# A change to a kernel

A Trainium2 kernel in raw Bass. Each change is traced through the code before it is run; then its result is given, and at the end why.

## The inputs

From the reference program:

~~~python
kernel_name = 'mk_recurrent_d2_jaxref_r8_8f3f67'
~~~

The reference program's inputs, by name, type and shape:

~~~text
L0_attn_w: float32 [4, 512, 128]
L0_attn_Wq: float32 [128, 128]
L0_attn_Wk: float32 [128, 128]
L0_attn_Wv: float32 [128, 128]
L0_attn_Wr: float32 [128, 128]
L0_attn_u_bias: float32 [16, 8]
L0_attn_v_bias: float32 [16, 8]
L0_ffn_w_gate: int32 [384, 128]
L0_ffn_w_up: int32 [384, 128]
L0_ffn_w_down: int32 [128, 384]
L1_attn_Wqkv: float32 [384, 128]
L1_attn_bqkv: float32 [384]
L1_attn_Wproj: float32 [128, 128]
L1_attn_bproj: float32 [128]
L1_ffn_Wr: float32 [128, 8]
L1_ffn_Wi: float32 [8, 128, 128]
L1_ffn_Wo: float32 [8, 128, 128]
~~~

## The kernel

This version passes the check below. Parts that the changes do not touch are left out, as marked.

~~~python
from contextlib import ExitStack
import numpy as np
import concourse.bass as bass
from concourse import mybir
from concourse.alu_op_type import AluOpType as ALU
ACT = mybir.ActivationFunctionType
AX = mybir.AxisListType
F32 = mybir.dt.float32
BF16 = mybir.dt.bfloat16
F16 = mybir.dt.float16
I32 = mybir.dt.int32
P = 128
NB, L, D = 4, 512, 128
H, DH = 16, 8
TPB = L // P
T = NB * TPB
HID = 384
E_CNT, TOPK = 8, 2
SCALE = 1.0 / float(np.sqrt(np.float32(DH)))
DEQ = 1.0 / 127.0
EPS = 1e-5
BIG = 1e30
# ... lines 23 to 28 stand in the diff
CHUNKS = RAWC // L
AHEAD = 4
BD_RING = 3
GROUP = 2
T_LAG = 2
VS = 32
OW = 2 * (DH + 1)
WQ, WV, WK, WG, WU, WD, WI, WP, WQKV = 0, 1, 2, 3, 6, 9, 12, 20, 21
# ... lines 37 to 40 left out
def tables():
# ... lines 42 to 47 left out
    place = np.zeros((D, 2 * L), np.float32)
# ... lines 49 to 67 left out
def build(nc, w, Wq, Wk, Wv, Wr, u_bias, v_bias, w_gate, w_up, w_down,
          Wqkv, bqkv, Wproj, bproj, Wr1, Wi, Wo, c_small, c_place, out):
    ctx = ExitStack()
    with ctx:
        def sb(name, shape, dt=F32):
# ... lines 73 to 80 stand in the diff
        windows = nc.dram_tensor("windows", (AHEAD, P, RAWC), F32, kind="Internal").ap()
        x = sb("x", [P, T, D])
        eps_col = sb("eps_col", [P, 1])
        exp_try = sb("exp_try", [P, 1])
        xn = sb("xn", [P, T, D])
        xnT = sb("xnT", [P, NB * L])
        stats = sb("stats", [P, T, 6])
        mean_var = sb("mean_var", [P, T, 2])
        rstd = sb("rstd", [P, T])
        w_nat = sb("w_nat", [P, WBLOCKS, D])
        w_int = sb("w_int", [P, 9, D], I32)
        wT_all = sb("wT", [P, D + WBLOCKS * D + E_CNT])
        wrT = wT_all[:, 0:D]
        wT = wT_all[:, D:]
        qkv_st = sb("qkv_st", [P, TPB, QKVR])
        gated = sb("gated", [P, 4 * D])
        wr_nat = qkv_st[:, :, :].rearrange("p t c -> p (t c)")[:, E_CNT * D:E_CNT * D + D]
        small = sb("small", [P, P + E_CNT * E_CNT + OW])
        ident = small[:, 0:P]
        tri = small[:, P:P + E_CNT * E_CNT]
        pick = small[:, P + E_CNT * E_CNT:]
        ub_col = sb("ub_col", [P, 1])
        vb_col = sb("vb_col", [P, 1])
        b_row = sb("b_row", [P, QKVR + D])
# ... lines 105 to 117 stand in the diff
            n = int(np.prod(shape))
            names = "abcd"[:len(shape)]
            return work[:, at:at + n].rearrange(f"p ({' '.join(names)}) -> p {' '.join(names)}",
                                                **dict(zip(names, shape)))
# ... lines 122 to 127 stand in the diff
                    turned_w_room]
        bd = [a.rearrange("p (i n) -> p i n", i=TPB) for a in bd_rooms]
        s_sb = area(2 * RAWC, 4, L)
        probT = arena[:, 0:2 * TPB * L].rearrange("p (a c n) -> p a c n", a=2, c=TPB)
        o_sb = arena[:, 2 * TPB * L:2 * TPB * L + 2 * L].rearrange("p (a n) -> p a n", a=2)
        bank = [ctx.enter_context(nc.psum_tensor(f"bank{i}", [P, 2, 512], F32)) for i in range(4)]
        def B(i):
            return bank[i // 2][:, i % 2, :]
        in_x = [sem(f"in_x{i}") for i in range(2)]
        in_wr, in_place, in_w0, in_wint, in_w1, in_small, in_bias, in_b1 = (
            sem(n) for n in ("in_wr", "in_place", "in_w0", "in_wint", "in_w1", "in_small", "in_bias", "in_b1"))
        block = ctx.enter_context(nc.Block())
        S = {}
        def s_(name):
# ... lines 142 to 164 stand in the diff
        outr = out.rearrange("b (i p) c -> p (b i) c", p=P)
        TURNS = 6
        turn_bank = (0, 1, 6, 4, 0, 1)
        def turn_blocks(k):
# ... lines 169 to 184 stand in the diff
            return B(4 + g % 2)
        act_chunks = [0]
        for g in range(PAIRS * CHUNKS):
            act_chunks.append(act_chunks[-1] + by_act(g))
        def after_raw_out(eng, g):
            if by_act(g):
                eng.wait_ge(S["raw_act"], act_chunks[g + 1])
            else:
                eng.wait_ge(S["raw_dve"], g + 1 - act_chunks[g + 1])
# ... lines 194 to 210 left out
        Q_AT = {(0, 2): 1, (7, 0): 2, (14, 0): 3}
        V_AT = {(1, 0): 1, (9, 0): 2, (12, 2): 3}
        K_AT = {(3, 0): 1, (11, 0): 2, (17, 0): 3}
        NORM_AT = {4: 2, 11: 3}
        def earlier(n, i, by):
            return divmod(TPB * n + i - by, TPB)
# ... lines 217 to 268 left out
        BIASES = QKVR + D
        bias_room = w_int[:, :, :].rearrange("p a n -> p (a n)").bitcast(BF16)
        bias_split = [bias_room[:, k * BIASES:(k + 1) * BIASES] for k in range(SPLITS)]
        bias_rows = bias_room[:, SPLITS * BIASES:(SPLITS + 1) * BIASES]
        ones_rows = bias_room[:, (SPLITS + 1) * BIASES:(SPLITS + 1) * BIASES + P]
        @block.sync
        def _(sp):
            sp.dma_start(x[:, 0:TPB, :], xr[:, 0:TPB, :]).then_inc(in_x[0], 16)
            sp.dma_start(wr_nat, Wr).then_inc(in_wr, 16)
# ... lines 278 to 285 left out
            sp.dma_start(wT[:, WBLOCKS * D:], Wr1).then_inc(in_w1, 16)
            sp.dma_start(w_nat[:, WI:WI + E_CNT, :], Wi.rearrange("e d h -> d e h")).then_inc(in_w1, 16)
            sp.dma_start(x[:, TPB:T, :], xr[:, TPB:T, :]).then_inc(in_x[1], 16)
            def store_rp(k, lo, hi):
                for s in range(SLOTS):
                    sp.dma_start(rp_parts[s, :, lo:hi].rearrange("d h n -> h d n"),
                                 rp_split[lo * DH:hi * DH, s % SPLITS, :]).then_inc(rp_out[k], 16)
            def load_rp(k, lo, hi):
                sp.wait_ge(rp_out[min(k, 1)], 16 * SLOTS)
                for r in range(SPLITS):
                    rows = slice(r * SPLITS * DH, (r + 1) * SPLITS * DH)
# ... lines 297 to 330 stand in the diff
                if n >= AHEAD:
                    sp.wait_ge(window_in[(n - AHEAD) % BD_RING][half], 16 * ((n - AHEAD) // BD_RING + 1))
                cols = slice(half * RAWC // 2, (half + 1) * RAWC // 2)
                sp.dma_start(windows[n % AHEAD, :, cols], raw_sb[:, n % 2, cols]).then_inc(window_out[n % 2][half], 16)
# ... lines 335 to 349 left out
                    load_half(n, half)
            sp.wait_ge(S["rp_split"], 2)
# ... lines 352 to 374 stand in the diff
            def load_l1():
                for parity in range(2):
                    for half in range(2):
                        sp.wait_ge(window_out[parity][half], 16 * PAIRS // 2)
                sp.wait_ge(S["spilled"], 16 * (NB - 1))
                sp.dma_start(l1[:, 0:NB - 1].rearrange("p n i c -> p (n i c)"),
                             l1_rows.rearrange("p t c -> p (t c)")).then_inc(S["l1_in"], 16)
            for n in range(PAIRS):
                b, at = l1_step(n)
# ... lines 384 to 398 stand in the diff
                    load_half(n + 2, 1)
                if n + AHEAD < PAIRS:
                    store_half(n + AHEAD, 0)
                if n + 3 < PAIRS:
# ... lines 403 to 410 stand in the diff
                sp.dma_start(group(outr, i), group(x, i)).then_inc(S["stored"], 16)
            sp.wait_ge(S["stored"], 16 * TPB)
        @block.gpsimd
# ... lines 414 to 420 stand in the diff
            def done(ins):
                order[0] += 1
# ... lines 423 to 425 left out
            def one_columns(half):
                pool.wait_ge(S["v_zero"], 3 * half + 1)
                for odd in range(2):
                    at = odd * (DH + 1) + DH
                    pool.memset(v_ext[:, half, :, odd::2, at:at + 1], 1.0).then_inc(S["v_zero"], 1)
            one_columns(0)
# ... lines 432 to 437 stand in the diff
            def normed_0(b, i):
                t = TPB * b + i
                pool.wait_ge(S["offset_0"], 1)
                pool.tensor_scalar(xn[:, t, :], x[:, t, :], rstd[:, t:t + 1], offset[:, t:t + 1],
                                   ALU.mult, ALU.add).then_inc(S["xn_ready"], 1)
            pool.wait_ge(in_b1, 32)
            pool.wait_ge(S["init"], 3)
            pool.wait_ge(S["cast"], 3)
            zero = ones_rows
            done(pool.memset(bias_rows, 0.0))
            done(pool.memset(zero, 0.0))
            for k in range(SPLITS):
                zeros = zero[:, 0:1].to_broadcast([P, BIASES])
                done(pool.tensor_tensor(bias_split[k], b_row[:, :], zeros, ALU.add))
                if k < SPLITS - 1:
                    done(pool.tensor_tensor(b_row[:, :], b_row[:, :], bias_split[k], ALU.subtract))
                row = slice(32 * k, 32 * k + 1)
                done(pool.tensor_tensor(bias_rows[row, :], bias_split[k][row, :], zeros[row, :], ALU.add))
            pool.memset(ones_rows, 1.0).then_inc(S["bias_rows"], 1)
            def spread_values(b):
                pool.wait_ge(S["v_out"], b + 1)
                if b >= 2:
                    pool.wait_ge(S["pvd"], (b - 1) * H)
                for odd in range(2):
                    at = odd * (DH + 1)
                    pool.tensor_copy(v_ext[:, b % 2, :, odd::2, at:at + DH],
                                     o_all[:, TPB * b:TPB * b + TPB, odd::2, 0:DH]).then_inc(S["v_ext"], 1)
# ... lines 465 to 469 left out
            def shift(U):
                pool.wait_ge(S["summed"], U + 1)
                pool.tensor_scalar(s_sb[:, U % 4, :], s_sb[:, U % 4, :], -1.0, s_max[:, U % 8:U % 8 + 1],
                                   ALU.mult, ALU.add).then_inc(S["shifted"], 1)
            def heads(a):
                return a.rearrange("p t (h d) -> p t h d", h=H)
            def gate_over(b, lo, hi):
# ... lines 477 to 480 left out
                pool.tensor_tensor(f, f, batch(o_all, b)[:, lo:hi, :, 0:DH], ALU.mult).then_inc(S["gate_over"], 1)
            def normed(b, i):
                t = TPB * b + i
                pool.wait_ge(S["offset"], b + 1)
                pool.tensor_scalar(xn[:, t, :], x[:, t, :], rstd[:, t:t + 1], offset[:, t:t + 1],
                                   ALU.mult, ALU.add).then_inc(S["xn2"], 1)
            def expert_sum(b, i):
# ... lines 488 to 493 left out
                pool.tensor_tensor(moe[:, k, :], moe[:, k, :], tmp[:, 0:D], ALU.add).then_inc(S["moe_part"], 1)
            def old_dots(p):
                if p == IN_HEADS:
                    pool.wait_ge(S["l1_in"], 16)
                if p >= len(dot_rooms):
                    pool.wait_ge(S["dots_sum"], p - len(dot_rooms) + 1)
                old_product(pool, p).then_inc(S["dots_old"], 1)
            for n in range(PAIRS):
                b, at = l1_step(n)
                for i in range(TPB):
# ... lines 504 to 507 left out
                        normed_0(NORM_AT[n], i)
                    if earlier(n, i, 6) in TURN_AT:
# ... lines 510 to 516 stand in the diff
                    if n == H and i == 0:
                        pool.wait_ge(S["v_zero"], 6)
# ... lines 519 to 523 left out
                    if (at, i) in ((11, 2), (13, 0), (14, 2)) or ((at, i) == (15, 2) and n < PAIRS - 1):
                        expert_sum(b, {11: 0, 13: 1, 14: 2, 15: 3}[at])
            for p in range(IN_HEADS, OLD):
                if p == UNDER_NORM:
                    pool.wait_ge(S["xn3_v"], 2)
# ... lines 529 to 531 left out
        def _(act):
            act.dma_start(small[:, :], c_small).then_inc(in_small, 16)
            act.dma_start(place, c_place).then_inc(in_place, 16)
            act.dma_start(vb_col[:, :], v_bias.rearrange("h (d o) -> (h d) o", o=1)).then_inc(in_bias, 16)
            act.dma_start(ub_col[:, :], u_bias.rearrange("h (d o) -> (h d) o", o=1)).then_inc(in_bias, 16)
            def deviations_0(lo, hi):
                act.wait_ge(S["aggr"], hi)
                act.activation(rstd[:, lo:hi], mean_var[:, lo:hi, 1], ACT.Sqrt, bias=eps_col[:, 0:1]).then_inc(S["sd"], 1)
            def xnT_out(b, src):
                act.wait_ge(S["turned_a"], b + 2)
                act.activation(xnT_room(b), src, ACT.Copy).then_inc(S["evac_a"], 1)
            def x_high(b):
# ... lines 544 to 556 stand in the diff
                act.wait_ge(S["rest"], m + 1)
                act.activation(parts_room(m)[:, 1, :], rest_room(m), ACT.Copy).then_inc(S["part2"], 1)
            def v_out(b):
                act.wait_ge(S["vt"], b + 1)
                act.activation(batch(o_all, b)[:, :, :, 0:DH],
                               B(7).rearrange("p (t h d) -> p t h d", t=TPB, h=H), ACT.Copy).then_inc(S["v_out"], 1)
            act.wait_ge(S["turned_a"], 1)
            act.activation(wT_all[:, 0:L], B(0), ACT.Copy).then_inc(S["evac_a"], 1)
            act.dma_start(w_int[:, 0:3, :], w_gate.rearrange("(k p) c -> p k c", p=P)).then_inc(in_wint, 16)
            act.dma_start(w_int[:, 3:6, :], w_up.rearrange("(k p) c -> p k c", p=P)).then_inc(in_wint, 16)
            act.dma_start(w_int[:, 6:9, :], w_down.rearrange("d (k h) -> d k h", k=3)).then_inc(in_wint, 16)
            act.wait_ge(S["init"], 3)
            deviations_0(0, TPB)
            for k in range(2):
                act.wait_ge(S["rp_done"], k + 1)
                act.activation(rp_split[:, 0, k * L:(k + 1) * L], B(5 + k), ACT.Copy).then_inc(S["rp_high"], 1)
            xnT_out(0, B(1))
            for k in range(2):
                act.wait_ge(S["rp_rest"], k + 1)
# ... lines 576 to 586 stand in the diff
            act.wait_ge(S["evac_w"], 2)
            act.activation(w16, wT[:, WG * D:(WG + 6) * D], ACT.Copy).then_inc(S["w16"], 1)
            v_out(0)
            x_high(0)
            def gate_tanh(j):
                act.wait_ge(S["gu"], j + 1)
                if j == 0:
                    act.wait_ge(S["bias_rows"], 1)
# ... lines 595 to 603 left out
            def raw_out(g):
                act.wait_ge(S["raw_done"], g + 1)
# ... lines 606 to 609 left out
                act.activation(raw_spot(g), raw_bank(g), ACT.Copy).then_inc(S["raw_act"], 1)
# ... lines 611 to 630 left out
            def deviations(b):
                act.wait_ge(S["x2_ready"], b + 1)
                act.activation(batch(rstd, b), batch(mean_var, b)[:, :, 1], ACT.Sqrt,
                               bias=eps_col[:, 0:1]).then_inc(S["sd2"], 1)
# ... lines 635 to 654 left out
            def moe_tanh(b):
                if b < NB - 1:
                    act.wait_ge(S["moe_part"], TPB * b + TPB)
                    src = batch(moe, b)
                else:
                    act.wait_ge(S["late_sum"], TPB)
                    src = B(SUM3).rearrange("p (t c) -> p t c", t=TPB)
                act.activation(th_moe(b), src, ACT.Tanh, scale=0.5).then_inc(S["gth"], 1)
            for n in range(PAIRS):
                for i in range(TPB):
                    U = TPB * n + i
# ... lines 666 to 677 left out
                    if earlier(n, i, 1) in TURN_AT:
                        xnT_out(TURN_AT[earlier(n, i, 1)], B(7))
                    if earlier(n, i, 4) in TURN_AT:
                        x_high(TURN_AT[earlier(n, i, 4)])
# ... lines 682 to 698 stand in the diff
                    if at == 5 and i == 0:
                        xn_out(b, B(7))
# ... lines 701 to 706 left out
                    if U >= T_LAG:
# ... lines 708 to 715 left out
            for i in range(2):
                t = TPB * last + i
                act.wait_ge(S["offset"], NB)
                act.activation(xn[:, t, :], x[:, t, :], ACT.Identity, scale=rstd[:, t:t + 1],
                               bias=offset[:, t:t + 1]).then_inc(S["xn3_a"], 1)
# ... lines 721 to 723 left out
            for half in range(2):
                act.wait_ge(window_out[1][half], 16 * PAIRS // 2)
            for i in range(TPB):
                act.wait_ge(S["qkvd"], TPB * last + i + 1)
                act.activation(l1[:, last, i, :], B(QKV3[i])[:, 0:3 * D], ACT.Copy).then_inc(S["qkvb"], 1)
# ... lines 729 to 744 left out
            def attnT_out(i):
                act.wait_ge(S["attnT"], i + 1)
                act.activation(attnT[:, i * L:(i + 1) * L], B(TURN3[i % 2]), ACT.Copy).then_inc(S["attnTs"], 1)
# ... lines 748 to 752 left out
        def _(dve):
            c = [0]
            def link(ins):
                c[0] += 1
                ins.then_inc(S["qk"], 1)
                dve.wait_ge(S["qk"], c[0])
            def spreads_0(lo, hi):
                dve.wait_ge(in_x[lo > 0], 16)
                for t in range(lo, hi):
                    dve.bn_stats(stats[:, t, :], x[:, t, :]).then_inc(S["dve_self"], 1)
                for t in range(lo, hi):
# ... lines 764 to 769 stand in the diff
                dve.tensor_scalar(xn[:, t, :], x[:, t, :], mean_var[:, t, 0:1], rstd[:, t:t + 1],
                                  ALU.subtract, ALU.mult).then_inc(S["xn_ready"], 1)
            for k in range(2):
# ... lines 773 to 790 stand in the diff
                ins.then_inc(S["rest"], 1)
            def part3(m):
                dve.wait_ge(S["part2"], m + 1)
                dve.tensor_tensor(parts_room(m)[:, 2, :], rest_room(m), parts_room(m)[:, 1, :], ALU.subtract)\
# ... lines 795 to 805 stand in the diff
                dve.tensor_copy(wT[:, WG * D + k * L:WG * D + k * L + n], B(turn_bank[k])[:, 0:n]).then_inc(S["evac_w2"], 1)
            def hidden_gate(j):
                dve.wait_ge(S["th"], j + 1)
                dve.scalar_tensor_tensor(out=hg, in0=th, scalar=1.0, in1=B(7),
                                         op0=ALU.add, op1=ALU.mult).then_inc(S["hg"], 1)
            def hidden_up(j):
                dve.wait_ge(S["up"], j + 1)
                dve.wait_ge(S["hg"], j + 1)
                dve.tensor_tensor(hidden[:, j % 3, :], B(7), hg, ALU.mult).then_inc(S["hT"], 1)
            def ffn_out(b):
                dve.wait_ge(S["th2"], b + 1)
                dve.scalar_tensor_tensor(out=ffn[:, 4 * b:4 * b + 4, :].rearrange("p t c -> p (t c)"), in0=th,
                                         scalar=1.0, in1=B(7), op0=ALU.add, op1=ALU.mult).then_inc(S["ffn_ready"], 1)
            def raw_out(g):
                n, c = divmod(g, CHUNKS)
                dve.wait_ge(S["raw_done"], g + 1)
# ... lines 822 to 824 left out
                dve.tensor_copy(raw_spot(g), raw_bank(g)).then_inc(S["raw_dve"], 1)
# ... lines 826 to 830 left out
            dve.wait_ge(S["sd"], 2)
            link(dve.reciprocal(rstd[:, TPB:T], rstd[:, TPB:T]))
            dve.scalar_tensor_tensor(out=offset[:, TPB:T], in0=mean_var[:, TPB:T, 0], scalar=-1.0, in1=rstd[:, TPB:T],
                                     op0=ALU.mult, op1=ALU.mult).then_inc(S["offset_0"], 1)
# ... lines 835 to 910 left out
            def experts(b, i, src):
# ... lines 912 to 916 left out
                for e in range(1, MOE_DVE):
                    ins = dve.scalar_tensor_tensor(out=m, in0=src[:, e * D:(e + 1) * D], scalar=gate[:, i, e:e + 1], in1=m,
# ... lines 919 to 922 left out
            def moe_gate(b):
                dve.wait_ge(S["gth"], b + 1)
                m = batch(moe, b)
                dve.scalar_tensor_tensor(out=m, in0=th_moe(b), scalar=1.0,
                                         in1=m if b < NB - 1 else B(SUM3).rearrange("p (t c) -> p t c", t=TPB),
                                         op0=ALU.add, op1=ALU.mult)\
                    .then_inc(S["moe_gated"], 1)
            def old_sums(p):
                n, m = divmod(p, NB - 1)
                if p < IN_HEADS:
                    dve.wait_ge(S["dots_own"], p + 1)
                else:
                    dve.wait_ge(S["dots_old"], p + 1 - IN_HEADS)
                dve.tensor_reduce(sc[:, n, m, :], dot_room(p).rearrange("p (a d) -> p a d", d=DH), AX.X, ALU.add)\
                    .then_inc(S["dots_sum"], 1)
            for n in range(PAIRS):
                for i in range(TPB):
                    U = TPB * n + i
                    for part in ((i,) if i < TPB - 1 else (i, i + 1)):
                        if n + AHEAD < PAIRS and not by_act((n + AHEAD) * CHUNKS + part):
                            raw_out((n + AHEAD) * CHUNKS + part)
                    add_scores(U)
# ... lines 945 to 950 left out
                        hidden_up(3 * b + k)
# ... lines 952 to 968 stand in the diff
                    if at == 2 and i == 0:
# ... lines 970 to 975 left out
                    if at == 3 and i == 2:
                        after(variances(b, 0, TPB, spread))
                        dve.sem_inc(S["x2_ready"], 1)
# ... lines 979 to 986 left out
                    if old_slot(n, i) >= 0:
                        if old_slot(n, i) == 0:
                            dve.wait_ge(S["l1_in"], 16)
                        old_product(dve, old_slot(n, i)).then_inc(S["dots_own"], 1)
            last = NB - 1
            fh, oh = heads(batch(ffn, last)), batch(o_all, last)
            def over(lo, hi):
                dve.wait_ge(S["o_evac"], (NB * H - H + hi) // GROUP)
# ... lines 995 to 1055 left out
            dve.tensor_tensor(sc, sc, total.unsqueeze(2).to_broadcast([P, NB, NB, TPB * H]), ALU.mult).then_inc(S["probs"], 1)
            def values(i):
# ... lines 1058 to 1061 left out
                dve.tensor_tensor(attn[:, :, i, :], a[:, :, 0], a[:, :, 1], ALU.add).then_inc(S["attn"], 1)
            def result1(i):
                dve.wait_ge(S["moe_gated"], NB)
# ... lines 1065 to 1068 left out
                dve.tensor_tensor(group(x, i), group(x, i), m, ALU.add).then_inc(S["fin"], 1)
# ... lines 1070 to 1078 left out
        def _(pe):
            pe.wait_ge(in_small, 16)
            pe.wait_ge(in_wr, 16)
            pe.wait_ge(in_w0, 48)
            for j in range(4):
                ins = pe.transpose(B(0)[:, j * P:(j + 1) * P], w_nat[:, j - 1, :] if j else wr_nat, ident)
            ins.then_inc(S["turned_a"], 1)
            pe.wait_ge(in_place, 16)
# ... lines 1087 to 1092 stand in the diff
                    ins = pe.transpose(dst[:, j * P:(j + 1) * P], xn[:, TPB * b + j, :], ident)
                ins.then_inc(S["turned_a"], 1)
            def product_0(b, blk, dst):
                pe.wait_ge(S["evac_a"], b + 2)
                pe.matmul(dst, wT[:, blk * D:(blk + 1) * D], xnT_room(b), start=True, stop=True).then_inc(S["proj"], 1)
            def make_v(b):
                pe.wait_ge(S["evac_a"], b + 2)
                for i in range(TPB):
                    ins = pe.matmul(B(7)[:, i * D:(i + 1) * D], xnT_room(b)[:, i * P:(i + 1) * P],
                                    wT[:, WV * D:(WV + 1) * D], start=True, stop=True)
                ins.then_inc(S["vt"], 1)
            def turn_weights(k):
                for j, blk in enumerate(turn_blocks(k)):
                    ins = pe.transpose(B(turn_bank[k])[:, j * P:(j + 1) * P], w_nat[:, blk, :], ident)
                ins.then_inc(S["turned_w"], 1)
# ... lines 1108 to 1113 stand in the diff
            for k in range(TURNS):
# ... lines 1115 to 1137 stand in the diff
                if k == 0:
                    pe.wait_ge(S["x_low"], b + 1)
# ... lines 1140 to 1156 left out
            def down(b):
                pe.wait_ge(S["hT"], 3 * b + 3)
                for i in range(TPB):
                    for k in range(3):
                        ins = pe.matmul(B(7)[:, i * P:(i + 1) * P], hidden[:, k, i * P:(i + 1) * P],
                                        wT[:, (WD + k) * D:(WD + k + 1) * D], start=(k == 0), stop=(k == 2))
                ins.then_inc(S["down"], 1)
            pe.wait_ge(S["evac_w2"], 2)
            pe.wait_ge(S["init"], 3)
# ... lines 1166 to 1183 stand in the diff
                pe.wait_ge(S["shifted"], U + 1)
                if U >= 2:
                    pe.wait_ge(S["exped"], U - 1)
                for c in range(TPB):
                    ins = pe.transpose(B(2 + U % 2)[:, c * P:(c + 1) * P], s_sb[:, U % 4, c * P:(c + 1) * P], ident)
                ins.then_inc(S["turned"], 1)
            def values(n):
                b, h = divmod(n, H)
# ... lines 1192 to 1199 left out
                ins.then_inc(S["pvd"], 1)
            def after_bank7(n):
# ... lines 1202 to 1209 stand in the diff
                        pe.wait_ge(S["v_out"], 3)
                    if at == 13:
                        pe.wait_ge(S["v_out"], 4)
# ... lines 1213 to 1220 stand in the diff
                        pe.wait_ge(S["evac_b"], b)
                    if at == 7:
# ... lines 1223 to 1305 left out
            for n in range(PAIRS):
                for i in range(TPB):
                    U = TPB * n + i
# ... lines 1309 to 1328 left out
                    if (n, i) in Q_AT:
                        if n == 7:
                            pe.wait_ge(S["hT"], 3)
                        if n == 14:
                            pe.wait_ge(S["o_evac"], n // 2 - 1)
# ... lines 1334 to 1341 stand in the diff
                    if (n, i) in K_AT:
                        if n == 3:
# ... lines 1344 to 1348 left out
                        product_0(K_AT[n, i], WK, B(7))
# ... lines 1350 to 1406 left out
            def project_attn(i):
                if i >= 2:
                    pe.wait_ge(S["fin"], i - 1)
                bank = B(PROJ3[i % 2])
                pe.wait_ge(S["attnTs"], i + 1)
                for n in range(NB):
                    dst = bank[:, n * D:(n + 1) * D]
# ... lines 1414 to 1440 left out
~~~

## The check

Each version is built for the chip and then run in the instruction-level simulator with its race detector on. The run must end, and the outputs must be finite and agree with the reference within bounds. A version can fail by a data race, a semaphore race, a deadlock, NaN or inf, wrong values, a read of memory that it has not written, or a refusal by the build. The simulator fills memory that was never written with NaN and refuses most reads of bytes that still belong to an earlier tile. The race detector takes semaphore waits and drains, with what follows from them, as order. Queue order serves between TensorE's matmuls and transposes, except in the row-tile case below; on another engine it does not order a compute instruction's write after an earlier compute instruction's read, whatever the distance. It also counts as data races, when nothing orders them, two engines on one PSUM bank and 32-partition quadrant, reads included; two matmuls from different row tiles of one tiling mode into one bank and quadrant; and two Pool instructions in which different Q7 cores both read or both write the same 16 partitions, the cores being counted from each operand's start partition. A wait on an engine's compute instruction covers its earlier compute instructions. Most reads of SBUF or PSUM bytes last written under another tensor's name are refused, padding included.

## Change 1, to the kernel above

~~~diff
--- before.py
+++ after.py
@@ -23,6 +23,7 @@
 SPLITS = 3
 SLOTS = 2 * SPLITS - 1
 ROWS = SPLITS * SPLITS * DH
+Q_RING = 5
 PAIRS = NB * H
 WIN = L + P
 RAWC = TPB * WIN
@@ -73,8 +74,7 @@
             return ctx.enter_context(nc.sbuf_tensor(name, shape, dt))
         def sem(name):
             return ctx.enter_context(nc.semaphore(name))
-        qv_parts = nc.dram_tensor("qv_parts", (NB, H, SPLITS, DH, L), BF16, kind="Internal").ap()
-        qu_parts = nc.dram_tensor("qu_parts", (NB, H, SPLITS, DH, L), BF16, kind="Internal").ap()
+        q_parts = nc.dram_tensor("q_parts", (NB, H, SPLITS, DH, L), BF16, kind="Internal").ap()
         k_parts = nc.dram_tensor("k_parts", (NB, H, SLOTS, DH, L), BF16, kind="Internal").ap()
         rp_parts = nc.dram_tensor("rp_parts", (SLOTS, DH, H, 2 * L), BF16, kind="Internal").ap()
         l1_rows = nc.dram_tensor("l1_rows", (P, T - TPB, 3 * D), F32, kind="Internal").ap()
@@ -105,13 +105,14 @@
         ffn = sb("ffn", [P, T, D])
         o_all = sb("o_all", [P, T, H, DH + 1])
         rp_st = sb("rp_st", [P, H, 2 * L], BF16)
-        qu_st = sb("qu_st", [P, 2, GROUP, L], BF16)
-        qv_st = sb("qv_st", [P, 2, GROUP, L + 2], BF16)
+        q_st = sb("q_st", [P, Q_RING - 1, GROUP, L + 2], BF16)
         k_st = sb("k_st", [P, 2, GROUP, L], BF16)
         v_ext = sb("v_ext", [P, 2, TPB, H, VS])
         s_max = sb("s_max", [P, 8])
         second_v = v_ext[:, 1].rearrange("p c h d -> p (c h d)")
         wo1 = second_v[:, 0:E_CNT * D].rearrange("p (e c) -> p e c", e=E_CNT)
+        late_q = w_int[:, :, :].rearrange("p a n -> p (a n)").bitcast(BF16)[:, 0:GROUP * (L + 2)]
+        q_rooms = [q_st[:, i] for i in range(Q_RING - 1)] + [late_q.rearrange("p (h n) -> p h n", h=GROUP)]
         arena = sb("arena", [P, 3 * NB * SPLITS * L // 2])
         work = sb("work", [P, 7680])
         def area(at, *shape):
@@ -122,6 +123,11 @@
         place = area(0, 2 * L)
         rp = area(2 * L, 2 * L)
         rp_split = arena[:, 2304:2304 + 3 * L].bitcast(BF16).rearrange("p (s n) -> p s n", s=SPLITS)
+        c_rooms = [arena[:, at:at + L].bitcast(BF16) for at in (1536, 3840, 4352)]
+        c_rest = area(6144, 2 * L)
+        diff = work[:, 7168:7169]
+        by_head = work[:, 7184:7184 + H]
+        by_wave = work[:, 7200:7200 + H]
         raw_sb = work[:, 0:2 * RAWC].rearrange("p (a n) -> p a n", a=2)
         turned_w_room = w_nat[:, 6:22, :].rearrange("p a n -> p (a n)")
         bd_rooms = [arena[:, 2 * RAWC:2 * RAWC + TPB * L], arena[:, 2 * RAWC + TPB * L:2 * RAWC + 2 * TPB * L],
@@ -142,23 +148,24 @@
             if name not in S:
                 S[name] = sem(name)
             return S[name]
-        names = ["cast", "dve_self", "sd", "xn_ready", "turned_a", "evac_a", "proj", "part1", "rest", "part2",
+        names = ["cast", "dve_self", "sd", "xn_ready", "turned_a", "evac_a", "proj", "part1", "rest", "part2", "by_head", "by_wave_done", "by_wave", "c_done", "c_high", "c_rest", "c_mid", "c_low",
                  "part3", "aggr", "init", "v_zero", "rp_done", "rp_high", "rp_rest", "rp_mid", "rp_split", "offset_0",
                  "turned_w", "evac_w", "evac_w2", "w16", "vt", "v_out", "v_ext", "x_high", "x_low",
                  "gu", "up", "th", "hg", "hT", "down", "th2", "ffn_ready",
                  "raw_done", "raw_act", "raw_dve", "scored", "summed", "shifted", "turned", "exped", "pvd", "o_out", "picked", "o_evac",
                  "qk", "x2_ready", "sd2", "xn2", "turned_b", "evac_b", "qkvd", "qkvb",
                  "wcd", "wcb", "moed", "moes", "lmax", "lexp", "pmax", "pexp", "attn", "attnT", "attnTs", "pj",
-                 "spilled", "l1_in", "logits", "late_sum", "dots_own", "dots_old", "dots_sum", "moe_gated", "xn3_a", "xn3_v",
+                 "spilled", "l1_in", "logits", "late_sum", "ones", "late_ones", "dots_own", "dots_old", "dots_sum", "moe_gated", "xn3_a", "xn3_v",
                  "gth", "fin", "stored", "pool_order", "bias_rows", "product_used", "product", "probs",
                  "den", "gate_over", "gated", "moe_own", "moe_part", "offset", "gate"]
         for n in names:
             s_(n)
-        parts_out = [sem(f"parts_out{m}") for m in range(3 * NB)]
+        parts_out = [sem(f"parts_out{m}") for m in range(2 * NB)]
         rp_out = [sem(f"rp_out{i}") for i in range(2)]
         ld_rp = [sem(f"ld_rp{i}") for i in range(3)]
-        ld_qv = [sem(f"ld_qv{i}") for i in range(2)]
-        ld_quk = [sem(f"ld_quk{i}") for i in range(2)]
+        ld_q = [sem(f"ld_q{i}") for i in range(Q_RING)]
+        ld_k = [sem(f"ld_k{i}") for i in range(2)]
+        c_in = sem("c_in")
         window_out = [[sem(f"window_out{i}_{half}") for half in range(2)] for i in range(2)]
         window_in = [[sem(f"window_in{i}_{half}") for half in range(2)] for i in range(BD_RING)]
         xr = w.rearrange("b (i p) c -> p (b i) c", p=P)
@@ -169,16 +176,14 @@
             return range(WG + 4 * k, min(WG + 4 * k + 4, WBLOCKS))
         flat_st = qkv_st[:, :, :].rearrange("p t c -> p (t c)")
         def parts_room(m):
-            room = arena[:, 768 * m:768 * m + 768] if m < 3 else flat_st[:, 768 * ((m - 3) % 2):768 * ((m - 3) % 2) + 768]
+            room = (arena if m < 2 else flat_st)[:, 768 * (m % 2):768 * (m % 2) + 768]
             return room.bitcast(BF16).rearrange("p (s n) -> p s n", s=SPLITS)
         def rest_room(m):
-            if m < 3:
-                return work[:, 5120 + L * m:5120 + L * m + L]
-            return second_v[:, 1024:1024 + L] if m % 3 == 1 else wT[:, WG * D:WG * D + L]
+            return work[:, 5120 + L * m:5120 + L * m + L] if m < 2 else wT[:, WG * D:WG * D + L]
         def xnT_room(b):
             return xnT[:, 0:L] if b == 0 else gated[:, :]
         def after_parts(eng, m):
-            eng.wait_ge(parts_out[m], 16 * (SLOTS if m % 3 == 2 else SPLITS))
+            eng.wait_ge(parts_out[m], 16 * (SLOTS if m % 2 else SPLITS))
         def by_act(g):
             return g % CHUNKS in RAW_ACT
         def raw_bank(g):
@@ -297,34 +302,33 @@
                     sp.dma_start(rp_st[rows, lo:hi, :].rearrange("a h n -> a (h n)"),
                                  rp_parts[r:r + SPLITS, :, lo:hi].rearrange("s d h n -> (s d) (h n)")).then_inc(ld_rp[k], 16)
             def store_part(m):
-                b, kind = divmod(m, 3)
+                b, kind = divmod(m, 2)
                 sp.wait_ge(S["part3"], m + 1)
-                rows = (qv_parts, qu_parts, k_parts)[kind][b]
-                for s in range(SLOTS if kind == 2 else SPLITS):
+                rows = (q_parts, k_parts)[kind][b]
+                for s in range(SLOTS if kind else SPLITS):
                     sp.dma_start(rows[:, s], parts_room(m)[:, s % SPLITS, :]).then_inc(parts_out[m], 16)
-            def load_qv(g):
+            def load_q(g):
                 b, h = divmod(GROUP * g, H)
                 if h == 0:
-                    after_parts(sp, 3 * b)
-                if g >= 2:
-                    sp.wait_ge(S["raw_done"], CHUNKS * GROUP * (g - 1))
+                    after_parts(sp, 2 * b)
+                if g == Q_RING - 1:
+                    sp.wait_ge(S["late_ones"], 2)
+                if g >= Q_RING:
+                    sp.wait_ge(S["scored"], TPB * GROUP * (g - Q_RING + 1))
                 for r in range(SPLITS):
                     rows = slice(r * SPLITS * DH, (r + 1) * SPLITS * DH)
-                    sp.dma_start(qv_st[rows, g % 2, :, 0:L],
-                                 qv_parts[b, h:h + GROUP].rearrange("h s d n -> (s d) h n")).then_inc(ld_qv[g % 2], 16)
-            def load_quk(g):
+                    sp.dma_start(q_rooms[g % Q_RING][rows, :, 0:L],
+                                 q_parts[b, h:h + GROUP].rearrange("h s d n -> (s d) h n")).then_inc(ld_q[g % Q_RING], 16)
+            def load_k(g):
                 b, h = divmod(GROUP * g, H)
                 if h == 0:
-                    after_parts(sp, 3 * b + 1)
-                    after_parts(sp, 3 * b + 2)
+                    after_parts(sp, 2 * b + 1)
                 if g >= 2:
                     sp.wait_ge(S["scored"], TPB * GROUP * (g - 1))
                 for r in range(SPLITS):
                     rows = slice(r * SPLITS * DH, (r + 1) * SPLITS * DH)
-                    sp.dma_start(qu_st[rows, g % 2],
-                                 qu_parts[b, h:h + GROUP].rearrange("h s d n -> (s d) h n")).then_inc(ld_quk[g % 2], 16)
                     sp.dma_start(k_st[rows, g % 2],
-                                 k_parts[b, h:h + GROUP, r:r + SPLITS].rearrange("h s d n -> (s d) h n")).then_inc(ld_quk[g % 2], 16)
+                                 k_parts[b, h:h + GROUP, r:r + SPLITS].rearrange("h s d n -> (s d) h n")).then_inc(ld_k[g % 2], 16)
             def store_half(n, half):
                 for c in ((0, 1, 2), (3, 4))[half]:
                     after_raw_out(sp, CHUNKS * n + c)
@@ -352,23 +356,23 @@
             store_rp(0, 0, AHEAD)
             store_part(0)
             load_rp(0, 0, AHEAD)
-            load_qv(0)
+            sp.wait_ge(S["ones"], 2)
+            load_q(0)
+            load_q(1)
             store_part(1)
-            store_part(2)
-            load_qv(1)
             store_window(0)
-            load_quk(0)
+            load_k(0)
             store_rp(1, AHEAD, H)
             store_window(1)
             load_rp(1, AHEAD, 2 * AHEAD)
             load_window(0)
             store_window(2)
-            load_qv(2)
+            load_q(2)
             load_window(1)
             store_window(3)
-            load_qv(3)
+            load_q(3)
             sp.dma_start(wo1, Wo.rearrange("e h d -> h e d")).then_inc(in_w1, 16)
-            load_quk(1)
+            load_k(1)
             def store_l1(b):
                 sp.wait_ge(S["qkvb"], TPB * (b + 1))
                 sp.dma_start(l1_rows[:, TPB * b:TPB * b + TPB, :], qkv_st[:, :, 0:3 * D]).then_inc(S["spilled"], 16)
@@ -384,15 +388,15 @@
                 if n == 1:
                     load_rp(2, 2 * AHEAD, H)
                 if n in (2, 9, 16):
-                    m = {2: 3, 9: 6, 16: 9}[n]
-                    store_part(m)
-                    store_part(m + 1)
+                    store_part({2: 2, 9: 4, 16: 6}[n])
                 if n in (5, 13, 19):
-                    store_part({5: 5, 13: 8, 19: 11}[n])
+                    store_part({5: 3, 13: 5, 19: 7}[n])
                 if at == 11:
                     store_l1(b)
                 if n % GROUP == 0 and n + 2 * GROUP <= PAIRS and n >= GROUP:
-                    load_quk(n // GROUP + 1)
+                    load_k(n // GROUP + 1)
+                if n % GROUP == 0 and n + GROUP * Q_RING <= PAIRS:
+                    load_q(n // GROUP + Q_RING - 1)
                 if n == 0:
                     load_half(2, 0)
                 if n + 2 < PAIRS:
@@ -403,8 +407,6 @@
                     load_half(n + 3, 0)
                 if n + AHEAD < PAIRS:
                     store_half(n + AHEAD, 1)
-                if n % GROUP == 1 and n + AHEAD + 3 < PAIRS:
-                    load_qv((n + AHEAD + 3) // GROUP)
             load_l1()
             for i in range(TPB):
                 sp.wait_ge(S["fin"], i + 1)
@@ -414,7 +416,11 @@
         def _(pool):
             pool.memset(eps_col[:, :], EPS).then_inc(S["init"], 1)
             pool.memset(b_row[:, 3 * D:QKVR], 0.0).then_inc(S["init"], 1)
-            pool.memset(qv_st[:, :, :, L:], 0.0).then_inc(S["init"], 1)
+            pool.memset(q_st[64:96], 1.0).then_inc(S["ones"], 1)
+            pool.wait_ge(S["ones"], 1)
+            pool.memset(q_st[:, :, :, L:], 0.0).then_inc(S["ones"], 1)
+            pool.wait_ge(S["ones"], 2)
+            pool.sem_inc(S["init"], 1)
             pool.dma_start(b_row[:, 0:3 * D], bqkv.partition_broadcast(P)).then_inc(in_b1, 16)
             pool.dma_start(b_row[:, QKVR:], bproj.partition_broadcast(P)).then_inc(in_b1, 16)
             order = [0]
@@ -432,6 +438,13 @@
             pool.wait_ge(in_wint, 48)
             for k in range(3):
                 pool.tensor_copy(w_nat[:, WG + 3 * k:WG + 3 * k + 3, :], w_int[:, 3 * k:3 * k + 3, :]).then_inc(S["cast"], 1)
+            pool.wait_ge(S["c_low"], 1)
+            for s in range(SPLITS):
+                pool.dma_start(rp_st[ROWS + s:ROWS + s + 1].rearrange("a h n -> (a h) n"), c_rooms[s][0:H, :]).then_inc(c_in, 16)
+            pool.wait_ge(S["cast"], 3)
+            pool.memset(q_rooms[Q_RING - 1][64:96], 1.0).then_inc(S["late_ones"], 1)
+            pool.wait_ge(S["late_ones"], 1)
+            pool.memset(q_rooms[Q_RING - 1][:, :, L:], 0.0).then_inc(S["late_ones"], 1)
             def x_low(b):
                 pool.wait_ge(S["x_high"], b + 1)
                 pool.tensor_tensor(x16[:, b, 1], xnT_room(b), x16[:, b, 0], ALU.subtract).then_inc(S["x_low"], 1)
@@ -510,7 +523,6 @@
                         x_low(TURN_AT[earlier(n, i, 6)])
                     if n == H - 1 and i == 1:
                         pool.wait_ge(S["wcd"], 2)
-                        pool.wait_ge(S["part3"], 11)
                         pool.memset(second_v, 0.0).then_inc(S["v_zero"], 1)
                     if n == H - 1 and i == 2:
                         one_columns(1)
@@ -544,13 +556,13 @@
                 act.wait_ge(S["evac_a"], b + 2)
                 act.activation(x16[:, b, 0], xnT_room(b), ACT.Copy).then_inc(S["x_high"], 1)
             def part1(m, src):
-                b, kind = divmod(m, 3)
-                act.wait_ge(S["proj"], 2 * b + (1 if kind < 2 else 2))
-                if m >= 5:
+                b, kind = divmod(m, 2)
+                act.wait_ge(S["proj"], 2 * b + 1 + kind)
+                if m >= 4:
                     after_parts(act, m - 2)
                 dst = parts_room(m)[:, 0, :]
-                if kind < 2:
-                    act.activation(dst, src, ACT.Identity, bias=(vb_col, ub_col)[kind][:, 0:1]).then_inc(S["part1"], 1)
+                if kind == 0:
+                    act.activation(dst, src, ACT.Identity, bias=ub_col[:, 0:1]).then_inc(S["part1"], 1)
                 else:
                     act.activation(dst, src, ACT.Copy).then_inc(S["part1"], 1)
             def part2(m):
@@ -576,11 +588,13 @@
                 act.activation(rp_split[:, 1, k * L:(k + 1) * L], rp[:, k * L:(k + 1) * L], ACT.Copy).then_inc(S["rp_mid"], 1)
             act.wait_ge(in_bias, 32)
             part1(0, B(2))
-            part1(1, B(2))
+            act.wait_ge(S["c_done"], 2)
+            act.activation(c_rooms[0][0:H], bank[2][0:H].rearrange("p a n -> p (a n)"), ACT.Copy).then_inc(S["c_high"], 1)
             part2(0)
-            part1(2, B(3))
+            part1(1, B(3))
+            act.wait_ge(S["c_rest"], 1)
+            act.activation(c_rooms[1][0:H], c_rest[0:H], ACT.Copy).then_inc(S["c_mid"], 1)
             part2(1)
-            part2(2)
             for k in range(2):
                 act.wait_ge(S["turned_w"], k + 1)
                 act.activation(wT[:, WG * D + k * L:WG * D + (k + 1) * L], B(turn_bank[k]), ACT.Copy).then_inc(S["evac_w"], 1)
@@ -682,17 +696,13 @@
                     if earlier(n, i, 1) in V_AT:
                         v_out(V_AT[earlier(n, i, 1)])
                     if earlier(n, i, 1) in Q_AT:
-                        m = 3 * Q_AT[earlier(n, i, 1)]
-                        part1(m, B(7))
-                        part1(m + 1, B(7))
+                        part1(2 * Q_AT[earlier(n, i, 1)], B(7))
                     if earlier(n, i, 2) in Q_AT:
-                        part2(3 * Q_AT[earlier(n, i, 2)])
-                    if earlier(n, i, 3) in Q_AT:
-                        part2(3 * Q_AT[earlier(n, i, 3)] + 1)
+                        part2(2 * Q_AT[earlier(n, i, 2)])
                     if earlier(n, i, 1) in K_AT:
-                        part1(3 * K_AT[earlier(n, i, 1)] + 2, B(7))
+                        part1(2 * K_AT[earlier(n, i, 1)] + 1, B(7))
                     if earlier(n, i, 2) in K_AT:
-                        part2(3 * K_AT[earlier(n, i, 2)] + 2)
+                        part2(2 * K_AT[earlier(n, i, 2)] + 1)
                     b, at = l1_step(n)
                     if at == 1 and i == 1 and b >= 1:
                         moe_tanh(b - 1)
@@ -764,6 +774,12 @@
                     dve.wait_ge(S["dve_self"], t + 1)
                     dve.bn_aggr(mean_var[:, t, :], stats[:, t, :]).then_inc(S["aggr"], 1)
             spreads_0(0, TPB)
+            dve.wait_ge(in_small, 16)
+            dve.wait_ge(in_bias, 32)
+            dve.tensor_reduce(by_head, ident.rearrange("p (h d) -> p h d", d=DH), AX.X, ALU.add).then_inc(S["qk"], 1)
+            c[0] += 1
+            link(dve.tensor_tensor(diff, vb_col, ub_col, ALU.subtract))
+            dve.tensor_scalar(by_head, by_head, diff, None, ALU.mult).then_inc(S["by_head"], 1)
             dve.wait_ge(S["sd"], 1)
             link(dve.reciprocal(rstd[:, 0:TPB], rstd[:, 0:TPB]))
             for t in range(TPB):
@@ -773,18 +789,20 @@
                 cols = slice(k * L, k * L + L)
                 dve.wait_ge(S["rp_high"], k + 1)
                 dve.tensor_tensor(rp[:, cols], B(5 + k), rp_split[:, 0, cols], ALU.subtract).then_inc(S["rp_rest"], 1)
+            dve.wait_ge(S["by_wave_done"], 1)
+            dve.tensor_copy(by_wave, B(4)[:, 0:H]).then_inc(S["by_wave"], 1)
             for k in range(2):
                 cols = slice(k * L, k * L + L)
                 dve.wait_ge(S["rp_mid"], k + 1)
                 dve.tensor_tensor(rp_split[:, 2, cols], rp[:, cols], rp_split[:, 1, cols], ALU.subtract)\
                     .then_inc(S["rp_split"], 1)
             def rest(m, src):
-                b, kind = divmod(m, 3)
-                dve.wait_ge(S["part1"], m + 2 if kind == 0 else m + 1)
-                if m >= 5:
-                    dve.wait_ge(S["part3"], m - 1)
-                if kind < 2:
-                    ins = dve.scalar_tensor_tensor(out=rest_room(m), in0=src, scalar=(vb_col, ub_col)[kind][:, 0:1],
+                b, kind = divmod(m, 2)
+                dve.wait_ge(S["part1"], m + 1)
+                if m >= 3:
+                    dve.wait_ge(S["part3"], m)
+                if kind == 0:
+                    ins = dve.scalar_tensor_tensor(out=rest_room(m), in0=src, scalar=ub_col[:, 0:1],
                                                    in1=parts_room(m)[:, 0, :], op0=ALU.add, op1=ALU.subtract)
                 else:
                     ins = dve.tensor_tensor(rest_room(m), src, parts_room(m)[:, 0, :], ALU.subtract)
@@ -795,11 +813,14 @@
                     .then_inc(S["part3"], 1)
             dve.wait_ge(in_bias, 32)
             rest(0, B(2))
-            rest(1, B(2))
+            dve.wait_ge(S["c_high"], 1)
+            dve.tensor_tensor(c_rest[0:H], bank[2][0:H].rearrange("p a n -> p (a n)"), c_rooms[0][0:H], ALU.subtract)\
+                .then_inc(S["c_rest"], 1)
             part3(0)
-            rest(2, B(3))
+            rest(1, B(3))
+            dve.wait_ge(S["c_mid"], 1)
+            dve.tensor_tensor(c_rooms[2][0:H], c_rest[0:H], c_rooms[1][0:H], ALU.subtract).then_inc(S["c_low"], 1)
             part3(1)
-            part3(2)
             for k in range(2, TURNS):
                 dve.wait_ge(S["turned_w"], k + 1)
                 n = len(turn_blocks(k)) * D
@@ -952,17 +973,13 @@
                     if i == TPB - 1 and n % 2 == 1 and n >= 3:
                         outputs(n // 2 - 1)
                     if earlier(n, i, 1) in Q_AT:
-                        m = 3 * Q_AT[earlier(n, i, 1)]
-                        rest(m, B(7))
-                        rest(m + 1, B(7))
+                        rest(2 * Q_AT[earlier(n, i, 1)], B(7))
                     if earlier(n, i, 3) in Q_AT:
-                        part3(3 * Q_AT[earlier(n, i, 3)])
-                    if earlier(n, i, 4) in Q_AT:
-                        part3(3 * Q_AT[earlier(n, i, 4)] + 1)
+                        part3(2 * Q_AT[earlier(n, i, 3)])
                     if earlier(n, i, 1) in K_AT:
-                        rest(3 * K_AT[earlier(n, i, 1)] + 2, B(7))
+                        rest(2 * K_AT[earlier(n, i, 1)] + 1, B(7))
                     if earlier(n, i, 3) in K_AT:
-                        part3(3 * K_AT[earlier(n, i, 3)] + 2)
+                        part3(2 * K_AT[earlier(n, i, 3)] + 1)
                     b, at = l1_step(n)
                     if at == 1 and i == 2 and b >= 1:
                         moe_gate(b - 1)
@@ -1087,6 +1104,8 @@
             pe.wait_ge(S["evac_a"], 1)
             for k in range(2):
                 pe.matmul(B(5 + k), wrT, place[:, k * L:(k + 1) * L], start=True, stop=True).then_inc(S["rp_done"], 1)
+            pe.wait_ge(S["by_head"], 1)
+            pe.matmul(B(4)[:, 0:H], wr_nat, by_head, start=True, stop=True).then_inc(S["by_wave_done"], 1)
             def turn_xn_0(b, dst):
                 pe.wait_ge(S["xn_ready"], TPB * (b + 1))
                 for j in range(TPB):
@@ -1108,6 +1127,11 @@
             turn_xn_0(0, B(1))
             product_0(0, WQ, B(2))
             product_0(0, WK, B(3))
+            pe.wait_ge(S["by_wave"], 1)
+            pe.wait_ge(S["rp_high"], 1)
+            pe.wait_ge(S["rp_rest"], 1)
+            for k in range(2):
+                pe.matmul(B(4 + k)[0:H, :], by_wave, place[:, k * L:(k + 1) * L], start=True, stop=True).then_inc(S["c_done"], 1)
             make_v(0)
             pe.wait_ge(S["cast"], 3)
             pe.wait_ge(in_w1, 64)
@@ -1115,23 +1139,28 @@
                 if k == 2:
                     pe.wait_ge(S["rp_high"], 2)
                     pe.wait_ge(S["rp_rest"], 2)
+                if k == 3:
+                    pe.wait_ge(S["c_high"], 1)
+                    pe.wait_ge(S["c_rest"], 1)
                 if k >= 4:
                     pe.wait_ge(S["evac_w"], k - 3)
                 turn_weights(k)
             def raw(g):
                 n, c = divmod(g, CHUNKS)
                 h = n % H
-                slot = n // GROUP % 2
+                slot = n // GROUP % Q_RING
+                if c == 0 and n == 0:
+                    pe.wait_ge(c_in, 16 * SPLITS)
                 if c == 0 and n % GROUP == 0:
-                    pe.wait_ge(ld_qv[slot], 16 * SPLITS * (n // (2 * GROUP) + 1))
+                    pe.wait_ge(ld_q[slot], 16 * SPLITS * (n // (Q_RING * GROUP) + 1))
                 if c == 0:
                     if n in (0, AHEAD, 2 * AHEAD):
                         pe.wait_ge(ld_rp[n // AHEAD], 48)
                 if g >= 2:
                     after_raw_out(pe, g - 2)
                 for at, width, q, e in PIECES[c]:
-                    ins = pe.matmul(raw_bank(g)[:, at:at + width], qv_st[0:ROWS, slot, n % GROUP, q:q + P], rp_st[0:ROWS, h, e:e + width],
-                                    start=True, stop=True)
+                    ins = pe.matmul(raw_bank(g)[:, at:at + width], q_rooms[slot][0:ROWS + SPLITS, n % GROUP, q:q + P],
+                                    rp_st[0:ROWS + SPLITS, h, e:e + width], start=True, stop=True)
                 ins.then_inc(S["raw_done"], 1)
             def gate(j):
                 b, k = divmod(j, 3)
@@ -1166,18 +1195,18 @@
             for g in range(AHEAD * CHUNKS):
                 raw(g)
             pe.wait_ge(S["evac_w2"], TURNS - 2)
-            pe.wait_ge(S["part1"], 3)
-            pe.wait_ge(S["rest"], 3)
+            pe.wait_ge(S["part1"], 2)
+            pe.wait_ge(S["rest"], 2)
             pe.wait_ge(S["v_out"], 1)
             pe.wait_ge(S["w16"], 1)
             def scores(U):
                 n, i = divmod(U, TPB)
                 slot = n // GROUP % 2
                 if i == 0 and n % GROUP == 0:
-                    pe.wait_ge(ld_quk[slot], 32 * SPLITS * (n // (2 * GROUP) + 1))
+                    pe.wait_ge(ld_k[slot], 16 * SPLITS * (n // (2 * GROUP) + 1))
                 if U >= 2:
                     pe.wait_ge(S["summed"], U - 1)
-                pe.matmul(B(U % 2), qu_st[0:ROWS, slot, n % GROUP, i * P:(i + 1) * P],
+                pe.matmul(B(U % 2), q_rooms[n // GROUP % Q_RING][0:ROWS, n % GROUP, i * P:(i + 1) * P],
                           k_st[0:ROWS, slot, n % GROUP, :],
                           start=True, stop=True).then_inc(S["scored"], 1)
             def transpose(U):
@@ -1202,8 +1231,8 @@
                 b, at = divmod(n, H)
                 if b == 0:
                     if at in (3, 7, 11, 15):
-                        pe.wait_ge(S["part1"], {3: 6, 7: 8, 11: 9, 15: 11}[at])
-                        pe.wait_ge(S["rest"], {3: 6, 7: 8, 11: 9, 15: 11}[at])
+                        pe.wait_ge(S["part1"], {3: 4, 7: 5, 11: 6, 15: 7}[at])
+                        pe.wait_ge(S["rest"], {3: 4, 7: 5, 11: 6, 15: 7}[at])
                     if at == 5:
                         pe.wait_ge(S["evac_a"], 4)
                     if at == 9:
@@ -1213,8 +1242,8 @@
                 elif b < NB:
                     k = TPB * (b - 1)
                     if n == H + 1:
-                        pe.wait_ge(S["part1"], 12)
-                        pe.wait_ge(S["rest"], 12)
+                        pe.wait_ge(S["part1"], 2 * NB)
+                        pe.wait_ge(S["rest"], 2 * NB)
                     elif at in (1, 3):
                         pe.wait_ge(S["hT"], 3 * b + 1 + at // 2)
                     if at == 5:
@@ -1334,8 +1363,8 @@
                         product_0(Q_AT[n, i], WQ, B(7))
                     if (n, i) in V_AT:
                         if n == 1:
-                            pe.wait_ge(S["part1"], 5)
-                            pe.wait_ge(S["rest"], 5)
+                            pe.wait_ge(S["part1"], 3)
+                            pe.wait_ge(S["rest"], 3)
                         if n == 9:
                             pe.wait_ge(S["ffn_ready"], 1)
                         make_v(V_AT[n, i])
~~~

### Trace

1. Hunks in order.
- Constants: `Q_RING = 5`.
- DRAM: `qv_parts` and `qu_parts` become `q_parts`.
- SBUF: `q_st` [P,4,2,514] replaces `qu_st` and `qv_st`. `late_q` is carved from `w_int`, and `q_rooms` has five rooms.
- Scratch: `c_rooms` in `arena`; `c_rest`, `diff`, `by_head`, `by_wave` in `work`.
- Semaphores: `ones`, `late_ones`, `c_*`, `by_*`, `ld_q[5]`, `ld_k[2]`, `c_in`. Parts numbering goes from 3 to 2 per batch.
- SP: `load_q`, `load_k` and their new places.
- Pool: ones and zeros in `q_st`, three DMAs into `rp_st` rows 72..74, ones and zeros in `late_q`, and the removed `part3` 11 wait.
- ACT and DVE: parts renumbered, the c split added, `by_head` and `by_wave` added.
- PE: two small products in B(4), B(5), new raw operands with 75 rows, and new counts.

2. Algebra. (q+v)·r equals (q+u)·r + (v−u)·r. `diff` is vb−ub, and `by_head` sums the identity over 8 columns into a [128,16] head mask, then scales it. `wr_nat` transposed times `by_head` gives `by_wave`, and `by_wave` against `place` gives c, [16,1024]. Three bf16 parts go to `rp_st` rows 72..74, which need ones in q rows 72..74. The shift columns 512 and 513 are zeroed in all rows. The algebra holds.

3. Space. The removed tiles take 2·2·512·2 + 2·2·514·2 = 4096 + 4112 = 8208 B. The new one takes 4·2·514·2 = 8224 B. Growth is 16 B.

4. PSUM. Does B(4), B(5) clash? `by_wave_done` writes B(4)[:,0:16], and `by_wave` evacuates it before the c products. B(5) held rp chunk 0; PE waits `rp_high` 1 and `rp_rest` 1 first. Turn k=3 uses B(4) and waits for `c_high` and `c_rest`, which also cover B(5) before raw g=1. ACT reads the pair and signals `c_high`; DVE waits for it before its own read. No collision is found.

5. Scratch overlap. `rp_split` covers arena 2304..3840. The c rooms are 1536..2048, 3840..4352 and 4352..4864, and parts rooms 0 and 1 cover 0..1536. `c_rest` covers work 6144..7168, rest rooms 5120..6144, `diff` 7168, the two small tiles 7184..7216 within 7680. These are disjoint.

6. Same-engine dependencies on DVE. The reduce increments `qk`, `c[0]` is bumped, and `link` then waits for both before the `tensor_scalar` reads `by_head` and `diff`. That wait is what the Trainium skill's VectorE page asks of a same-engine read after write. Closed.

7. Counts. `proj` is 2b+1+kind for Q then K, matching two products per batch. `parts_out` is 48 for q (3 DMAs) and 80 for k (5). `ld_q` is 48 per group, expected as 48·(n//10+1). `ld_k` is 48·(n//4+1). PE waits 4, 5, 6, 7 for part1 follow the order K1, Q2, K2, Q3 after Q1 at 3. Sound.

8. Deadlock. Pool now waits for `c_low` before its late memsets. `c_low` needs `c_mid`, `c_rest`, `c_done`, `by_wave` and `by_head`; those need early inputs and PE work, not a Pool step placed after the wait. `init` still reaches 3 through two memsets and one `sem_inc`. No cycle appears.

9. `q_st` rooms. Pool sets rows 64..95 to 1, waits, zeroes columns 512.., and SP waits for `ones` 2 before `load_q(0)`. Loads write rows 0..71, columns 0..511 only, so rows 72..74 keep their ones through the ring. Rooms 0 to 3 are good. Reuse at g=5 waits for `scored` 8, which follows the raw products of that group on PE, since raw runs four pairs ahead.

10. `late_q`, room 4. It is `w_int` seen as bf16, columns 0..1027. Who else writes these bytes? `bias_room` is the same bitcast of `w_int`, and `bias_split[k]` begins at k·BIASES with BIASES = QKVR + D. `b_row` has at least 3·D columns for QKV plus 128, so BIASES is at least 512. Split 0 alone covers columns 0..511 or more on all 128 partitions; splits 1 and 2 continue from there, past 1028.

11. Which comes first on Pool? The new `pool.memset(q_rooms[Q_RING - 1][64:96], 1.0)` and the zero memset stand right after the casts, above `def x_low`. The bias section, `pool.wait_ge(in_b1, 32)` and then `done(pool.tensor_tensor(bias_split[k], b_row[:, :], zeros, ALU.add))`, stands below. So `late_ones` reaches 2 before the bias section starts, and that section overwrites rows 72..74 and columns 512, 513 of `late_q` with bias parts.

12. Does SP order its load after the bias section? At n=0, `n + GROUP * Q_RING <= PAIRS` is 10 <= 64, so `load_q(4)` is issued. Its h is 8, so there is no parts wait; g == 4 waits `late_ones` 2; g >= 5 is false. The DMA writes rows 0..71, columns 0..511 of both heads of `late_q`. SP's earlier waits are the input loads, `rp_out`, `parts_out`, `part3`, `rp_split`, `ones`, windows and raw evacuations of pairs 0..3. The raw products wait for `c_in`, `ld_q`, `ld_rp`, `init` and weight evacuations; no printed one is `bias_rows` or `pool_order`. The printed wait on `bias_rows` is ACT's in `gate_tanh(0)`. The calls and some prologue lines are left out, but the gate work belongs to the pair loop.

13. The opposite order: does Pool wait for `ld_q[4]` before writing `bias_split`? Its printed waits there are `in_b1`, `init` and `cast`, none raised by that load. The Pool writes and the DMA write hit the same bytes unordered in either direction.

14. Remaining place: the c DMA destination `"a h n -> (a h) n"` merges a one-partition dimension with heads, giving 16 runs within one partition. The Trainium skill forbids later dims that step partitions, which this is not; acceptance of a dim 0 inside a row is not settled, a small build risk. The removed `part3` 11 wait went with the removed use of `second_v` as a rest room.

15. Forecast. The strongest finding is the unordered pair on `w_int`: `load_q(4)` against the `bias_split` writes, present on every schedule as printed. Wrong values from spoiled ones in room 4 would follow at pairs 8 and 9, after the detector meets the race. A data race is expected first.

Verdict before the run: it fails with a data race (chance of passing: 4 in 100).

### Result

The version was refused by the build.

~~~text
AssertionError: Cannot rearrange SBTensorHandle or PSumTensorHandle across different partitions
  line 1467, in kernel: build(nc, *args, out)
  line 415, in build: @block.gpsimd
  line 443, in _: pool.dma_start(rp_st[ROWS + s:ROWS + s + 1].rearrange("a h n -> (a h) n"), c_rooms[s][0:H, :]).then_inc(c_in, 16)
~~~

## Trying a fix

Step 14 named this place: line 443 merges the partition dimension of `rp_st` with heads, which the rearrange assertion refuses. A repair needs one DMA per head and part, with `c_in` counted accordingly. Steps 11 to 13 hold as well, so `late_ones` moves behind `bias_split`.

~~~diff
--- before.py
+++ after.py
@@ -417,4 +417,5 @@
             pool.memset(eps_col[:, :], EPS).then_inc(S["init"], 1)
             pool.memset(b_row[:, 3 * D:QKVR], 0.0).then_inc(S["init"], 1)
+            pool.wait_ge(S["init"], 2)
             pool.memset(q_st[64:96], 1.0).then_inc(S["ones"], 1)
             pool.wait_ge(S["ones"], 1)
@@ -441,9 +442,6 @@
             pool.wait_ge(S["c_low"], 1)
             for s in range(SPLITS):
-                pool.dma_start(rp_st[ROWS + s:ROWS + s + 1].rearrange("a h n -> (a h) n"), c_rooms[s][0:H, :]).then_inc(c_in, 16)
-            pool.wait_ge(S["cast"], 3)
-            pool.memset(q_rooms[Q_RING - 1][64:96], 1.0).then_inc(S["late_ones"], 1)
-            pool.wait_ge(S["late_ones"], 1)
-            pool.memset(q_rooms[Q_RING - 1][:, :, L:], 0.0).then_inc(S["late_ones"], 1)
+                for h in range(H):
+                    pool.dma_start(rp_st[ROWS + s:ROWS + s + 1, h, :], c_rooms[s][h:h + 1, :]).then_inc(c_in, 16)
             def x_low(b):
                 pool.wait_ge(S["x_high"], b + 1)
@@ -467,4 +465,7 @@
                 row = slice(32 * k, 32 * k + 1)
                 done(pool.tensor_tensor(bias_rows[row, :], bias_split[k][row, :], zeros[row, :], ALU.add))
+            pool.memset(q_rooms[Q_RING - 1][64:96], 1.0).then_inc(S["late_ones"], 1)
+            pool.wait_ge(S["late_ones"], 1)
+            pool.memset(q_rooms[Q_RING - 1][:, :, L:], 0.0).then_inc(S["late_ones"], 1)
             pool.memset(ones_rows, 1.0).then_inc(S["bias_rows"], 1)
             def spread_values(b):
@@ -779,5 +780,5 @@
             dve.tensor_reduce(by_head, ident.rearrange("p (h d) -> p h d", d=DH), AX.X, ALU.add).then_inc(S["qk"], 1)
             c[0] += 1
-            link(dve.tensor_tensor(diff, vb_col, ub_col, ALU.subtract))
+            link(dve.tensor_tensor(diff, vb_col[:, :], ub_col[:, :], ALU.subtract))
             dve.tensor_scalar(by_head, by_head, diff, None, ALU.mult).then_inc(S["by_head"], 1)
             dve.wait_ge(S["sd"], 1)
@@ -1151,5 +1152,5 @@
                 slot = n // GROUP % Q_RING
                 if c == 0 and n == 0:
-                    pe.wait_ge(c_in, 16 * SPLITS)
+                    pe.wait_ge(c_in, 16 * SPLITS * H)
                 if c == 0 and n % GROUP == 0:
                     pe.wait_ge(ld_q[slot], 16 * SPLITS * (n // (Q_RING * GROUP) + 1))
~~~

Each DMA now has matching one-row shapes, and PE waits for 16·3·16 = 768. SP's load of room 4 follows the bias parts through `late_ones`. The `init` 2 wait orders the memset starting at partition 64, whose Q7 cores differ, after the earlier memsets. The two bias columns are sliced as elsewhere. Left-out users of `work`, `arena` or `w_int`, and the likely wait inside `done`, remain the risks. Chance of passing: 66 in 100.

The patched version passed the check.

The run confirms that the per-head DMAs build and that 768 on `c_in` suffices; it was not made on a chip. The patch cures the fault and gives up three DMAs for 48. "A repair needs one DMA per head and part" was too strong: this is one repair, and a way through DRAM, as `store_rp` and `load_rp` take with `rp_parts`, could also leave the partition axis of `rp_st` alone. The moved `late_ones` memsets, the `init` wait and the slices of `vb_col` and `ub_col` were not tested alone, so none is proven needed. That `done` waits is a guess at left-out lines.

## Why change 1 failed

The rule is the builder's: a rearrange of an `SBTensorHandle` or `PSumTensorHandle` may not merge the partition axis with another, even when its slice has length 1. The Trainium skill's SBUF page agrees in substance: partitions come from dim 0 of an access pattern alone. Before the change, `load_rp` alone is printed rearranging `rp_st`, with `"a h n -> a (h n)"`, which leaves the partition axis by itself.

On a chip. The build refuses this version, so no program exists and nothing reaches a chip.

The trace in hindsight. Step 14 reached the line and let it go: "acceptance of a dim 0 inside a row is not settled, a small build risk". It applied the page's rule only to later dims and left open whether a dim 0 of 16 steps inside one row is accepted, though the page has dim 0 step partitions. A doubt about the build also had to rank first, since a refused build never meets the race detector; step 15's forecast of a data race first was therefore wrong.

Steps 10 to 13 describe a second fault, which no run shows. The reading is likely right: the patched version raises `late_ones` after the `bias_split` writes, and so does not have it.

Step 9 called rooms 0 to 3 good and missed a likely third fault, also shown by no run. `pool.memset(q_st[64:96], 1.0)` counts its Q7 cores from partition 64, while the two memsets above it count from 0. Different cores then write partitions 64 to 79, and likewise 80 to 95, with no wait between them. The patched version waits for `init` 2 first.

To carry over. When a change adds a rearranged SBUF operand, check that the partition axis stays alone and first, even when its slice has length 1. Settle such a build doubt before ranking any race.
